# A change to a kernel

A Trainium2 kernel in Tile for eight cores. Each change is traced through the code before it is run; then its result is given, and at the end why.

## The inputs

From the reference program:

~~~python
kernel_name = 'mk_flamingo_gated_d1_seqx_r2_763abb'
~~~

The reference program's inputs, by name, type and shape, before any split over the cores:

~~~text
x: bfloat16 [16, 256, 2048]
ctx_1024: bfloat16 [16, 256, 512]
g_xattn: bfloat16 [1]
g_ffn: bfloat16 [1]
L0_xattn_Wq: bfloat16 [256, 256]
L0_xattn_Wk: bfloat16 [256, 256]
L0_xattn_Wv: bfloat16 [256, 256]
L0_xattn_Wskip: bfloat16 [256, 256]
L0_ffn_lora_A: bfloat16 [8, 16, 2048]
L0_ffn_lora_B: bfloat16 [8, 2048, 16]
L0_ffn_W: bfloat16 [2048, 2048]
L0_ffn_bias: bfloat16 [2048]
L0_ffn_lora_weights: bfloat16 [8]
~~~

## The kernel

This version passes the check below.

~~~python
import concourse.bass as bass
import concourse.tile as tile
from concourse import mybir
from concourse.libnrt import PhysicalAddress, get_dma_mask_from_physical, logical_to_physical_core_id
ALL = ("core_a", "core_b", "hbm")
BF = mybir.dt.bfloat16
F32 = mybir.dt.float32
ACT = mybir.ActivationFunctionType
ALU = mybir.AluOpType
AX = mybir.AxisListType
def input_shard_spec():
    return {
        "x": (ALL, None, None),
        "ctx_1024": (ALL, None, None),
        "L0_ffn_W": (ALL, None),
        "L0_ffn_lora_B": (None, ALL, None),
    }
def _phys(logical, node):
    return logical_to_physical_core_id(logical, node & 1, trn_type="TRN2")
def kernel(tc, ins, outs):
    nc = tc.nc
    out = outs[0]
    x, ctx = ins["x"], ins["ctx_1024"]
    P, N, M, C = 128, 2048, 512, 256
    NT, NCH = N // P, 4
    GROUPS = [list(range(8))]
    LO, HI = 2.0 ** -100, 2.0 ** 100
    from contextlib import ExitStack
    with ExitStack() as st:
        cst = st.enter_context(tc.sbuf_pool(name="cst", bufs=1))
        ps = st.enter_context(tc.psum_pool(name="ps", bufs=2))
        midp, wrkp = tc.sbuf_pool(name="mid", bufs=1), tc.sbuf_pool(name="wrk", bufs=2)
        mid, wrk = midp.__enter__(), wrkp.__enter__()
        early = tc.sbuf_pool(name="early", bufs=1, side="right")
        ear = early.__enter__()
        psep = tc.psum_pool(name="pse", bufs=2)
        pse = psep.__enter__()
        xs = [[cst.tile([P, N], BF, name=f"xs{b}{t}") for t in range(2)] for b in range(2)]
        cx = [mid.tile([P, 2, M], BF, name=f"cx{b}") for b in range(2)]
        wq = ear.tile([P, 4, 2, C], BF, name="wq")
        small = cst.tile([P, 2], BF, name="small")
        Wsh = ear.tile([P, 2, N], BF, name="Wsh")
        la = ear.tile([P, N], BF, name="la")
        lb = ear.tile([P, 2, 8, 16], BF, name="lb")
        lw = ear.tile([8, 1], BF, name="lw")
        bb = cst.tile([P, N], BF, name="bb")
        def wload(eng, i, k):
            eng.dma_start(out=wq[:, i], in_=ins["L0_xattn_" + k][:, :].rearrange("(t p) c -> p t c", p=P))
        nc.gpsimd.dma_start(out=small[:, 0:1], in_=ins["g_xattn"][:].partition_broadcast(P))
        nc.gpsimd.dma_start(out=small[:, 1:2], in_=ins["g_ffn"][:].partition_broadcast(P))
        nc.gpsimd.dma_start(out=lw[:], in_=ins["L0_ffn_lora_weights"][:].rearrange("(n a) -> n a", a=1))
        for k in range(2):
            sl = slice(k * 1024, (k + 1) * 1024)
            nc.sync.dma_start(out=xs[0][0][:, sl], in_=x[0, 0:P, sl])
            nc.scalar.dma_start(out=xs[0][1][:, sl], in_=x[0, P:2 * P, sl])
        wload(nc.sync, 0, "Wq")
        wload(nc.scalar, 1, "Wk")
        nc.scalar.dma_start(out=cx[0][:], in_=ctx[0, :, :].rearrange("(t p) m -> p t m", p=P))
        wload(nc.sync, 2, "Wv")
        wload(nc.sync, 3, "Wskip")
        nc.sync.dma_start(out=Wsh[:], in_=ins["L0_ffn_W"][:, :].rearrange("(t p) n -> p t n", p=P))
        nc.sync.dma_start(out=la[:], in_=ins["L0_ffn_lora_A"][:, :, :].rearrange("n r d -> (n r) d"))
        for t in range(2):
            nc.sync.dma_start(out=lb[:, t], in_=ins["L0_ffn_lora_B"][:, t * P:(t + 1) * P, :].rearrange("n p r -> p n r"))
        nc.sync.dma_start(out=xs[1][0][:], in_=x[1, 0:P, :])
        nc.sync.dma_start(out=cx[1][:], in_=ctx[1, :, :].rearrange("(t p) m -> p t m", p=P))
        nc.sync.dma_start(out=xs[1][1][:], in_=x[1, P:2 * P, :])
        nc.sync.dma_start(out=bb[:], in_=ins["L0_ffn_bias"][:].partition_broadcast(P))
        identf = mid.tile([P, P], F32, name="identf")
        nc.gpsimd.memset(identf[:], 1.0)
        nc.gpsimd.affine_select(out=identf[:], in_=identf[:], compare_op=ALU.is_equal, fill=0.0, base=0,
                                pattern=[[-1, P]], channel_multiplier=1)
        ident = cst.tile([P, P], BF, name="ident")
        nc.gpsimd.tensor_copy(ident[:], identf[:])
        eye2 = mid.tile([P, 2, C], BF, name="eye2")
        nc.gpsimd.memset(eye2[:], 0.0)
        for t in range(2):
            nc.gpsimd.tensor_copy(eye2[:, t, t * P:(t + 1) * P], identf[:])
        nhalf = cst.tile([P, 2], F32, name="nhalf")
        nc.gpsimd.memset(nhalf[:], -0.5)
        onesc = cst.tile([P, 1], BF, name="onesc")
        nc.gpsimd.memset(onesc[:], 1.0)
        VT = [mid.tile([P, 4, C + 2], BF, name=f"VT{b}") for b in range(2)]
        for b in range(2):
            nc.gpsimd.memset(VT[b][:, :, C:C + 2], 1.0)
        th = cst.tile([P, 2], F32, name="th")
        nc.scalar.activation(th[:], nhalf[:], ACT.Exp)
        nc.scalar.activation(th[:], small[:, 0:2], ACT.Tanh)
        tx, tf = th[:, 0:1], th[:, 1:2]
        sel = ear.tile([8, P], BF, name="sel")
        nc.gpsimd.memset(sel[:], 2.0)
        nc.gpsimd.affine_select(out=sel[:], in_=sel[:], compare_op=ALU.is_ge, fill=0.0, base=0,
                                pattern=[[1, P]], channel_multiplier=-16)
        nc.gpsimd.affine_select(out=sel[:], in_=sel[:], compare_op=ALU.is_ge, fill=0.0, base=15,
                                pattern=[[-1, P]], channel_multiplier=16)
        zeros = ear.tile([P, 512], BF, name="zeros")
        nc.vector.memset(zeros[:], 0.0)
        def warm_up():
            pz = ps.tile([P, 512], F32, name="pz", tag="sk")
            for _ in range(12):
                nc.tensor.matmul(pz[:], zeros[:, 0:P], zeros[:], start=True, stop=True)
        AT = mid.tile([P, 2, C], BF, name="AT")
        wvT = mid.tile([P, 2, C], BF, name="wvT")
        wsT = mid.tile([P, 2, C], F32, name="wsT")
        def prep_keys_weight():
            pa = pse.tile([P, 2, 512], F32, name="pa", tag="e")
            for h in range(2):
                for t in range(2):
                    nc.tensor.matmul(pa[:, h, 0:C], wq[:, 1, t, h * P:(h + 1) * P], wq[:, 0, t, :], start=(t == 0), stop=(t == 1))
            nc.scalar.activation(AT[:], pa[:, :, 0:C], ACT.Copy, scale=1.0 / 16.0)
        def prep_weight(i, dst):
            pv = ps.tile([P, 2, C], BF, name="pv", tag="sk")
            for h in range(2):
                for t in range(2):
                    nc.tensor.transpose(pv[:, h, t * P:(t + 1) * P], wq[:, i, t, h * P:(h + 1) * P], ident[:])
            nc.scalar.activation(dst[:], pv[:], ACT.Identity, scale=tx)
        st1 = cst.tile([P, 4, 4, 6], F32, name="st1")
        mv = cst.tile([P, 4, 2], F32, name="mv")
        rr = cst.tile([P, 4], F32, name="rr")
        S = [mid.tile([P, 2, C], BF, name=f"S{b}") for b in range(2)]
        Kr = [mid.tile([P, 2, M], BF, name=f"Kr{b}") for b in range(2)]
        def prep_values(b):
            pv = pse.tile([P, 4, C], F32, name="pvv", tag="e")
            for mt in range(4):
                for h in range(2):
                    nc.tensor.matmul(pv[:, mt, :], cx[b][:, h, mt * P:(mt + 1) * P], wvT[:, h, :], start=(h == 0), stop=(h == 1))
            nc.scalar.copy(VT[b][:, :, 0:C], pv[:])
        def bn(b, t, k):
            nc.vector.bn_stats(st1[:, b * 2 + t, k, :], xs[b][t][:, k * 512:(k + 1) * 512])
        def rstd(b, t):
            i = b * 2 + t
            nc.vector.bn_aggr(mv[:, i, :], st1[:, i, :, :].rearrange("p a b -> p (a b)"))
            nc.vector.tensor_scalar(rr[:, i:i + 1], mv[:, i, 1:2], 1e-5, None, ALU.add)
            nc.gpsimd.tensor_tensor(rr[:, i:i + 1], rr[:, i:i + 1], nhalf[:, 0:1], ALU.pow)
        def centre(b, t):
            i = b * 2 + t
            nc.vector.tensor_scalar(xs[b][t][:], xs[b][t][:], mv[:, i, 0:1], None, ALU.subtract)
        def stats(b, t):
            for k in range(4):
                bn(b, t, k)
            rstd(b, t)
            centre(b, t)
        def prep_keys(b, t):
            i = b * 2 + t
            pk = ps.tile([P, M], F32, name="pk", tag="acc")
            for h in range(2):
                nc.tensor.matmul(pk[:], AT[:, h, t * P:(t + 1) * P], cx[b][:, h, :], start=(h == 0), stop=(h == 1))
            nc.scalar.activation(Kr[b][:, t, :], pk[:], ACT.Identity, scale=rr[:, i:i + 1])
        def prep_skip(b, t):
            i = b * 2 + t
            nc.vector.scalar_tensor_tensor(S[b][:, t, :], wsT[:, t, :], rr[:, i:i + 1], eye2[:, t, :], ALU.mult, ALU.add)
        Wl = mid.tile([P, 7, 8, P], BF, name="Wl")
        WtA = cst.tile([P, 8, 4 * 1024], BF, name="WtA")
        bT = ear.tile([P, C], BF, name="bT")
        sums = ear.tile([P, 3], F32, name="sums")
        nmean = ear.tile([P, 3], F32, name="nmean")
        junk = ear.tile([P, N], BF, name="junk")
        def ffn_sums():
            for t in range(2):
                nc.vector.tensor_scalar(junk[:], Wsh[:, t, :], 1.0, 0.0, ALU.mult, ALU.add, accum_out=sums[:, t:t + 1])
            nc.vector.tensor_scalar(junk[:], la[:], 1.0, 0.0, ALU.mult, ALU.add, accum_out=sums[:, 2:3])
            nc.vector.tensor_scalar(nmean[:], sums[:], 1.0 / N, None, ALU.mult)
        def ffn_centre():
            for t in range(2):
                nc.vector.tensor_scalar(Wsh[:, t, :], Wsh[:, t, :], nmean[:, t:t + 1], None, ALU.subtract)
            return nc.vector.tensor_scalar(la[:], la[:], nmean[:, 2:3], None, ALU.subtract).ins
        def ffn_lora():
            pb = ps.tile([P, C], BF, name="pb", tag="acc")
            for t in range(2):
                nc.tensor.transpose(pb[:, t * P:(t + 1) * P], lb[:, t].rearrange("p n r -> p (n r)"), ident[:])
            pq = ps.tile([P, 1], F32, name="pq", tag="sk")
            nc.tensor.matmul(pq[:], sel[:], lw[:], start=True, stop=True)
            coef = ear.tile([P, 1], F32, name="coef")
            nc.vector.tensor_copy(coef[:], pq[:])
            nc.vector.tensor_scalar(bT[:], pb[:], coef[:], None, ALU.mult)
        def prep_ffn(k0, k1):
            for k in range(k0, k1, 4):
                pw = pse.tile([P, 4, C], F32, name="pw", tag="e")
                for j in range(4):
                    sl = slice((k + j) * P, (k + j + 1) * P)
                    nc.tensor.matmul(pw[:, j, :], la[:, sl], bT[:], start=True, stop=False)
                    for t in range(2):
                        nc.tensor.matmul(pw[:, j, t * P:(t + 1) * P], Wsh[:, t, sl], ident[:], start=False, stop=(t == 1))
                for eng, a in ((nc.scalar.copy, 0), (nc.vector.tensor_copy, 2)):
                    kk = k % 8 + a
                    dst = Wl[:, 0:6:5, kk:kk + 2, :] if k < 8 else Wl[:, 2:4, kk:kk + 2, :]
                    eng(dst.rearrange("p h k o -> p k h o"), pw[:, a:a + 2, :].rearrange("p k (h o) -> p k h o", h=2))
                if k == 4:
                    nc.vector.tensor_tensor(Wl[:, 1], Wl[:, 5], Wl[:, 0], ALU.subtract)
        def block_sums():
            nc.vector.tensor_tensor(Wl[:, 4], Wl[:, 3], Wl[:, 1], ALU.subtract)
            nc.vector.tensor_tensor(Wl[:, 5], Wl[:, 3], Wl[:, 5], ALU.subtract)
            nc.vector.tensor_tensor(Wl[:, 6], Wl[:, 2], Wl[:, 4], ALU.subtract)
        def bias_rows():
            nc.vector.tensor_scalar(bb[:], bb[:], tf, None, ALU.mult)
        x1T = [cst.tile([P, NT, C], BF, name=f"x1T{b}") for b in range(2)]
        cnt = cst.tile([P, 2], F32, name="cnt")
        cntb = cst.tile([P, 2], BF, name="cntb")
        tot = cst.tile([1, 1], F32, name="tot")
        good = cst.tile([1, 1], mybir.dt.int32, name="good")
        RI = [cst.tile([P, NT], F32, name=f"RI{b}") for b in range(2)]
        def scores(b, ch, parts=(0, 1), PT=None):
            if PT is None:
                PT = wrk.tile([P, 4, 512], BF, name="PT")
            for m2 in parts:
                e = pse.tile([P, 2, 512], F32, name="e", tag="e")
                for j in range(2):
                    for h in range(2):
                        nc.tensor.matmul(e[:, j, :], Kr[b][:, h, (2 * m2 + j) * P:(2 * m2 + j + 1) * P],
                                         xs[b][h][:, ch * 512:(ch + 1) * 512], start=(h == 0), stop=(h == 1))
                nc.scalar.activation(PT[:, 2 * m2:2 * m2 + 2, :], e[:], ACT.Exp)
            return PT
        def values(b, ch, PT, halves=(0, 2)):
            late = []
            for j0 in halves:
                sk = ps.tile([P, 2, C], F32, name="sk", tag="sk")
                for j in range(2):
                    sl = slice((ch * 4 + j0 + j) * P, (ch * 4 + j0 + j + 1) * P)
                    for h in range(2):
                        nc.tensor.matmul(sk[:, j, :], xs[b][h][:, sl], S[b][:, h, :], start=(h == 0), stop=(h == 1))
                for j in range(2):
                    nt = ch * 4 + j0 + j
                    acc = ps.tile([P, C + 1], F32, name="acc", tag="acc")
                    for mt in range(4):
                        nc.tensor.matmul(acc[:], PT[:, mt, (j0 + j) * P:(j0 + j + 1) * P], VT[b][:, mt, 0:C + 1],
                                         start=(mt == 0), stop=(mt == 3))
                    nc.vector.reciprocal(RI[b][:, nt:nt + 1], acc[:, C:C + 1])
                    tmp = wrk.tile([P, C], F32, name="tmp")
                    nc.scalar.activation(tmp[:], acc[:, 0:C], ACT.Identity, scale=RI[b][:, nt:nt + 1])
                    if late:
                        late.pop()()
                    late.append(lambda nt=nt, sk=sk[:, j, :], tmp=tmp: nc.vector.tensor_tensor(x1T[b][:, nt, :], sk, tmp[:], ALU.add))
            late.pop()()
        def flag(b):
            a = wrk.tile([P, NT], F32, name="fa")
            nc.vector.tensor_scalar(a[:], RI[b][:], LO, None, ALU.is_ge)
            nc.vector.scalar_tensor_tensor(a[:], RI[b][:], HI, a[:], ALU.is_le, ALU.mult, accum_out=cnt[:, b:b + 1])
        def flags():
            pc = ps.tile([1, 2], F32, name="pc", tag="acc")
            nc.tensor.matmul(pc[:], onesc[:], cntb[:], start=True, stop=True)
            two = wrk.tile([1, 2], F32, name="two")
            nc.vector.tensor_scalar(two[:], pc[:], 1.0, 0.0, ALU.mult, ALU.add, accum_out=tot[:])
            nc.vector.tensor_copy(good[:], tot[:])
        def exact_attention(b):
            for nt in range(NT):
                sl = slice(nt * P, (nt + 1) * P)
                pe = ps.tile([P, M], F32, name="pe", tag="acc")
                for h in range(2):
                    nc.tensor.matmul(pe[:], xs[b][h][:, sl], Kr[b][:, h, :], start=(h == 0), stop=(h == 1))
                nm = wrk.tile([P, 1], F32, name="nm")
                nc.vector.tensor_reduce(nm[:], pe[:], op=ALU.max, axis=AX.X, negate=True)
                p = wrk.tile([P, M], BF, name="p", tag="tmp")
                rs = wrk.tile([P, 1], F32, name="rs")
                nc.scalar.activation(p[:], pe[:], ACT.Exp, bias=nm[:], accum_out=rs[:])
                ri = wrk.tile([P, 1], F32, name="ri")
                nc.vector.reciprocal(ri[:], rs[:])
                nc.vector.tensor_scalar(p[:], p[:], ri[:], None, ALU.mult)
                pt = ps.tile([P, 4, P], BF, name="pt", tag="acc")
                for mt in range(4):
                    nc.tensor.transpose(pt[:, mt, :], p[:, mt * P:(mt + 1) * P], ident[:])
                pts = wrk.tile([P, 4, P], BF, name="pts", tag="tmp")
                nc.vector.tensor_copy(pts[:], pt[:])
                ac = ps.tile([P, C], F32, name="ac", tag="sk")
                for h in range(2):
                    nc.tensor.matmul(ac[:], xs[b][h][:, sl], S[b][:, h, :], start=(h == 0), stop=False)
                for mt in range(4):
                    nc.tensor.matmul(ac[:], pts[:, mt, :], VT[b][:, mt, 0:C], start=False, stop=(mt == 3))
                nc.scalar.copy(x1T[b][:, nt, :], ac[:])
        st2 = cst.tile([P, 4, 4, 6], F32, name="st2")
        mv2 = cst.tile([P, 4, 2], F32, name="mv2")
        s2 = cst.tile([P, 4], F32, name="s2")
        def ln2_units(b, t, ks, pool=ps, tag="acc"):
            i = b * 2 + t
            prs = pool.tile([P, len(ks), 512], BF, name="pr", tag=tag)
            for m, k in enumerate(ks):
                for j in range(4):
                    nc.tensor.transpose(prs[:, m, j * P:(j + 1) * P], x1T[b][:, k * 4 + j, t * P:(t + 1) * P], ident[:])
            for m, k in enumerate(ks):
                nc.vector.bn_stats(st2[:, i, k, :], prs[:, m])
                nc.vector.scalar_tensor_tensor(xs[b][t][:, k * 512:(k + 1) * 512], prs[:, m], mv[:, i, 0:1],
                                               bb[:, k * 512:(k + 1) * 512], ALU.add, ALU.add)
        def ln2_unit(b, t, k):
            ln2_units(b, t, (k,))
        def ln2_scale_a(b, t):
            i = b * 2 + t
            nc.vector.bn_aggr(mv2[:, i, :], st2[:, i, :, :].rearrange("p a b -> p (a b)"))
            nc.vector.tensor_scalar(s2[:, i:i + 1], mv2[:, i, 1:2], 1e-5, None, ALU.add)
            if b:
                nc.scalar.activation(s2[:, i:i + 1], s2[:, i:i + 1], ACT.Sqrt)
                nc.vector.reciprocal(s2[:, i:i + 1], s2[:, i:i + 1])
            else:
                nc.gpsimd.tensor_tensor(s2[:, i:i + 1], s2[:, i:i + 1], nhalf[:, 0:1], ALU.pow)
        def ln2_scale_b(b, t):
            i = b * 2 + t
            nc.vector.tensor_tensor(s2[:, i:i + 1], s2[:, i:i + 1], tf, ALU.mult)
        def ln2_scale(b, t):
            ln2_scale_a(b, t)
            ln2_scale_b(b, t)
        def ln2(b, t):
            for k in range(4):
                ln2_unit(b, t, k)
            ln2_scale(b, t)
        SB = [None, None]
        def sums_1(b):
            h = x1T[b]
            nc.vector.tensor_tensor(SB[b][:, 0], h[:, 0:8, P:C], h[:, 8:16, P:C], ALU.add)
        def sums_2(b):
            h = x1T[b]
            nc.vector.tensor_tensor(SB[b][:, 1], SB[b][:, 0], h[:, 0:8, 0:P], ALU.subtract)
        def sums_12(b):
            sums_1(b)
            sums_2(b)
        def sum_4(b):
            h = x1T[b]
            nc.vector.tensor_tensor(SB[b][:, 2], h[:, 8:16, 0:P], SB[b][:, 1], ALU.subtract)
        def sum_3(b):
            h = x1T[b]
            nc.vector.tensor_tensor(h[:, 0:8, P:C], h[:, 0:8, 0:P], h[:, 0:8, P:C], ALU.subtract)
        lpool = None
        SLOT = {1: 0, 2: 2, 3: 3, 4: 6, 5: 1, 6: 4, 7: 5}
        U = {}
        def left(b, p, kt):
            if p in (3, 5, 6):
                return SB[b][:, {3: 2, 5: 0, 6: 1}[p], kt, :]
            r, hi = {1: (0, 0), 2: (1, 0), 4: (1, 1), 7: (0, 1)}[p]
            return x1T[b][:, 8 * r + kt, hi * P:(hi + 1) * P]
        def product(blk, p):
            b, q0, nq = blk
            pool, tag = {1: (psf, "a"), 2: (ps, "sk"), 5: (psf, "c"), 6: (psf, "a"), 7: (psf, "c"), 3: (ps, "sk"), 4: (psf, "a")}[p]
            bank = pool.tile([P, nq * P], F32, name="fp", tag=tag)
            s0 = SLOT[p]
            W = WtA[:, q0:q0 + nq, s0 * 1024:(s0 + 1) * 1024] if s0 < 4 else WtB[:, q0:q0 + nq, (s0 - 4) * 1024:(s0 - 3) * 1024]
            for kt in range(8):
                nc.tensor.matmul(bank[:], left(b, p, kt), W[:, :, kt * P:(kt + 1) * P], start=(kt == 0), stop=(kt == 7))
            def add(t, h, src, split=False):
                i = b * 2 + t
                o = xs[b][t][:, q0 * C:(q0 + nq) * C].rearrange("p (q h o) -> p h q o", h=2, o=P)[:, h]
                if split and nq > 1:
                    part = (lpool or wrk).tile([P, nq * P], BF, name="part", tag="part" if lpool else "tmp", bufs=3 if lpool else 2)
                    nc.scalar.activation(part[:], src[:], ACT.Identity, scale=s2[:, i:i + 1])
                    nc.vector.tensor_tensor(o, part[:].rearrange("p (q o) -> p q o", o=P), o, ALU.add)
                else:
                    nc.vector.scalar_tensor_tensor(o, src[:].rearrange("p (q o) -> p q o", o=P), s2[:, i:i + 1], o, ALU.mult, ALU.add)
            if p == 1:
                if blk not in U:
                    U[blk] = cst.tile([P, nq * P], F32, name="u", tag="u", bufs=2)
                nc.scalar.copy(U[blk][:], bank[:])
                add(0, 0, U[blk])
            elif p == 2:
                add(0, 0, bank, True)
            elif p == 5:
                add(0, 1, bank, True)
                add(1, 1, bank, True)
            elif p == 6:
                nc.vector.tensor_tensor(U[blk][:], U[blk][:], bank[:], ALU.add)
                add(0, 1, U[blk])
            elif p == 7:
                nc.vector.tensor_tensor(U[blk][:], U[blk][:], bank[:], ALU.add)
                add(1, 1, U[blk])
                add(1, 0, U[blk])
            elif p == 3:
                add(0, 1, bank, True)
            else:
                add(1, 0, bank, True)
        def products(blk, ps_):
            for p in ps_:
                product(blk, p)
        def gather(b, name, pieces, own, lands):
            rows = [out[:, :, :].rearrange("(q b) c n -> b c q n", b=2)[b, t * P:(t + 1) * P] for t in range(2)]
            with tc.collective(replica_groups=GROUPS, shared_outs=[a[:] for a in lands], sems=len(pieces), stream=name) as cc:
                for arm in tc.SwitchCoreId([mybir.EngineType.Pool, mybir.EngineType.SP], n=256):
                    r = arm.logical % 8
                    l0 = arm.logical - r
                    if r:
                        tgt = PhysicalAddress.from_phys(_phys(l0, arm.node_id_4))
                        mask = get_dma_mask_from_physical(arm.pa.phys, tgt.phys)
                        for i, (t, c0, n, to) in enumerate(pieces):
                            cc.remote_dma(to[:, r - 1], xs[b][t][:, c0:c0 + n], remote_sem=cc.sems[i],
                                          pid=tgt.pnc, routing_id=tgt.rid, dma_engine_mask=mask)
                    else:
                        cc.wait_entry_barrier(synchronizes=[a[:] for a in lands])
                        inc = sum(bin(get_dma_mask_from_physical(_phys(l0 + q, arm.node_id_4), arm.pa.phys)).count("1")
                                  for q in range(1, 8))
                        for i, (t, c0, n, to) in enumerate(pieces):
                            for t1, c1, m in own.get(i, ()):
                                nc.sync.dma_start(out=rows[t1][:, 0, c1:c1 + m], in_=xs[b][t1][:, c1:c1 + m])
                            cc.wait_inc(cc.sems[i], inc, acquire=[to])
                            nc.sync.dma_start(out=rows[t][:, 1:8, c0:c0 + n], in_=to)
        PT = [[None] * NCH for _ in range(2)]
        ET = mybir.EngineType
        with tc.manual_schedule(engines={ET.PE, ET.Activation, ET.DVE}):
            warm_up()
            prep_keys_weight()
            prep_weight(2, wvT)
            for k in (0, 1):
                for t in range(2):
                    bn(0, t, 2 * k)
                    bn(0, t, 2 * k + 1)
                    if k:
                        rstd(0, t)
            centre(0, 0)
            centre(0, 1)
            prep_keys(0, 0)
            prep_keys(0, 1)
            prep_values(0)
            prep_weight(3, wsT)
            prep_skip(0, 0)
            prep_skip(0, 1)
            PT[0][0] = scores(0, 0)
            ffn_sums()
            PT[0][1] = scores(0, 1)
            values(0, 0, PT[0][0])
            ffn_lora()
            centred = ffn_centre()
            PT[0][2] = scores(0, 2)
            prep_ffn(0, 16)
        values(0, 1, PT[0][1])
        early.__exit__(None, None, None)
        wtb = st.enter_context(tc.sbuf_pool(name="wtb", bufs=1, side="right"))
        WtB = wtb.tile([P, 8, 3 * 1024], BF, name="WtB")
        def spread(k, a, z, dst):
            return cc.remote_dma_broadcast_einops(dst[:], Wl[:, a:z].rearrange("p s k o -> p (s k o)"), remote_sem=cc.sems[k],
                                                  repeat="R p f -> S p R f")
        with tc.collective(replica_groups=GROUPS, shared_outs=[WtA[:], WtB[:]], sems=2) as cc:
            incs = [spread(0, 0, 4, WtA)]
            with tc.issue_after(centred):
                stats(1, 0)
            PT[0][3] = scores(0, 3)
            values(0, 2, PT[0][2])
            with tc.issue_after(centred):
                stats(1, 1)
            for t in range(2):
                prep_keys(1, t)
                prep_skip(1, t)
            prep_values(1)
            PT[1][0] = scores(1, 0)
            values(0, 3, PT[0][3])
            flag(0)
            block_sums()
            incs.append(spread(1, 4, 7, WtB))
            cc.wait_inc(cc.sems[0], incs[0], acquire=[WtA[:]])
            cc.wait_inc(cc.sems[1], incs[1], acquire=[WtB[:]])
            with tc.issue_after(centred):
                bias_rows()
        SB[0] = cst.tile([P, 3, 8, P], BF, name="SB0")
        units = [(t, k) for t in range(2) for k in range(4)]
        b0 = [(0, 4 * g, 4) for g in range(2)]
        with tc.manual_schedule(engines={ET.PE, ET.Activation, ET.DVE}):
            for ch in range(NCH):
                if ch < 3:
                    ln2_units(0, ch // 2, (0, 1) if ch != 1 else (2, 3), pse, "e")
                    PT[1][ch + 1] = scores(1, ch + 1, (0,))
                if ch == 2:
                    ln2_scale_b(0, 0)
                values(1, ch, PT[1][ch], (0,))
                if ch < 3:
                    scores(1, ch + 1, (1,), PT[1][ch + 1])
                if ch == 0:
                    sums_1(0)
                elif ch == 1:
                    sums_2(0)
                    ln2_scale_a(0, 0)
                elif ch == 2:
                    sum_4(0)
                values(1, ch, PT[1][ch], (2,))
            psep.__exit__(None, None, None)
            psf = st.enter_context(tc.psum_pool(name="psf", bufs=2))
            flag(1)
            nc.vector.tensor_copy(cntb[:], cnt[:])
            product(b0[0], 1)
            flags()
            ln2_units(0, 1, (2, 3))
            ln2_scale_a(0, 1)
            product(b0[0], 2)
            ln2_scale_b(0, 1)
            products(b0[0], (5, 3))
        v = nc.values_load(good[0:1, 0:1], min_val=0, max_val=2 * N)
        with tc.If(v < 2 * N):
            for t in range(2):
                nc.sync.dma_start(out=xs[0][t][:], in_=x[0, t * P:(t + 1) * P, :])
                centre(0, t)
            for b in range(2):
                exact_attention(b)
            ln2(0, 0)
            ln2(0, 1)
            sums_12(0)
            sum_4(0)
            products(b0[0], (1, 2, 5, 3))
        sum_3(0)
        wrkp.__exit__(None, None, None)
        midp.__exit__(None, None, None)
        lpool = st.enter_context(tc.sbuf_pool(name="lpool", bufs=1))
        land = [lpool.tile([P, 7, 512], BF, name=f"land{t}") for t in range(6)]
        SB[1] = SB[0]
        def full(b, g, t, k):
            c0 = 1024 * g
            gather(b, f"g{b}{g}{t}", [(t, c0 + 512 * i, 512, land[k + i][:]) for i in range(2)], {1: [(t, c0, 1024)]}, land[k:k + 2])
        units = [(t, k) for t in range(2) for k in range(4)]
        def with_unit(blk, p):
            product(blk, p)
            ln2_unit(1, *units.pop(0))
            if not units or units[0] == (1, 0):
                ln2_scale(1, 0 if units else 1)
        with_unit(b0[0], 6)
        full(0, 0, 0, 0)
        with_unit(b0[0], 7)
        with_unit(b0[0], 4)
        full(0, 0, 1, 2)
        for p in (1, 2, 6, 5, 3):
            with_unit(b0[1], p)
        full(0, 1, 0, 4)
        sums_12(1)
        product(b0[1], 7)
        sum_4(1)
        sum_3(1)
        product(b0[1], 4)
        tc.no_sync_barrier()
        full(0, 1, 1, 0)
        def tail(name, cuts, used):
            pieces, own = [], {}
            for q, n, k, o in cuts:
                if pieces:
                    own[len(pieces)] = [(t, q0 * C, n0 * C) for t in range(2)]
                pieces += [(t, q * C, n * C, land[k + t][:, :, o:o + n * C]) for t in range(2)]
                q0, n0 = q, n
            own[len(pieces) - 1] = own.get(len(pieces) - 1, []) + [(t, q0 * C, n0 * C) for t in range(2)]
            for q, n, _, _ in cuts:
                products((1, q, n), (1, 2, 6, 5, 3, 7, 4))
            tc.no_sync_barrier()
            gather(1, name, pieces, own, [land[k] for k in used])
        tail("g10", ((0, 2, 2, 0), (2, 2, 4, 0)), (2, 3, 4, 5))
        tail("g11", ((4, 2, 0, 0), (6, 1, 2, 0), (7, 1, 2, 256)), (0, 1, 2, 3))
~~~

## The check

Each version is built for the chip and then run in the instruction-level simulator with its race detector on. The run must end, and the outputs must be finite and agree with the reference within bounds. A version can fail by a data race, a semaphore race, a deadlock, NaN or inf, wrong values, a read of memory that it has not written, or a refusal by the build. The simulator fills memory that was never written with NaN and refuses most reads of bytes that still belong to an earlier tile. Tile gives a tile its slot at its first write; tiles of one tag take their slots in the order in which the code first writes them, while other ready work may be reordered; a deadlock over slots is found when the kernel is built.

## Change 1, to the kernel above

~~~diff
--- before.py
+++ after.py
@@ -260,7 +260,7 @@
                     nc.tensor.transpose(pt[:, mt, :], p[:, mt * P:(mt + 1) * P], ident[:])
                 pts = wrk.tile([P, 4, P], BF, name="pts", tag="tmp")
                 nc.vector.tensor_copy(pts[:], pt[:])
-                ac = ps.tile([P, C], F32, name="ac", tag="sk")
+                ac = psf.tile([P, C], F32, name="ac", tag="a")
                 for h in range(2):
                     nc.tensor.matmul(ac[:], xs[b][h][:, sl], S[b][:, h, :], start=(h == 0), stop=False)
                 for mt in range(4):
@@ -325,13 +325,21 @@
             r, hi = {1: (0, 0), 2: (1, 0), 4: (1, 1), 7: (0, 1)}[p]
             return x1T[b][:, 8 * r + kt, hi * P:(hi + 1) * P]
         def product(blk, p):
+            product_add(blk, p, product_mm(blk, p))
+        def product_mm(blk, p, bank=None, middle=None):
             b, q0, nq = blk
             pool, tag = {1: (psf, "a"), 2: (ps, "sk"), 5: (psf, "c"), 6: (psf, "a"), 7: (psf, "c"), 3: (ps, "sk"), 4: (psf, "a")}[p]
-            bank = pool.tile([P, nq * P], F32, name="fp", tag=tag)
+            if bank is None:
+                bank = pool.tile([P, nq * P], F32, name="fp", tag=tag)
             s0 = SLOT[p]
             W = WtA[:, q0:q0 + nq, s0 * 1024:(s0 + 1) * 1024] if s0 < 4 else WtB[:, q0:q0 + nq, (s0 - 4) * 1024:(s0 - 3) * 1024]
             for kt in range(8):
+                if middle and kt == 4:
+                    middle()
                 nc.tensor.matmul(bank[:], left(b, p, kt), W[:, :, kt * P:(kt + 1) * P], start=(kt == 0), stop=(kt == 7))
+            return bank
+        def product_add(blk, p, bank):
+            b, q0, nq = blk
             def add(t, h, src, split=False):
                 i = b * 2 + t
                 o = xs[b][t][:, q0 * C:(q0 + nq) * C].rearrange("p (q h o) -> p h q o", h=2, o=P)[:, h]
@@ -367,7 +375,7 @@
                 product(blk, p)
         def gather(b, name, pieces, own, lands):
             rows = [out[:, :, :].rearrange("(q b) c n -> b c q n", b=2)[b, t * P:(t + 1) * P] for t in range(2)]
-            with tc.collective(replica_groups=GROUPS, shared_outs=[a[:] for a in lands], sems=len(pieces), stream=name) as cc:
+            with tc.collective(replica_groups=GROUPS, shared_outs=list(lands), sems=len(pieces), stream=name) as cc:
                 for arm in tc.SwitchCoreId([mybir.EngineType.Pool, mybir.EngineType.SP], n=256):
                     r = arm.logical % 8
                     l0 = arm.logical - r
@@ -378,7 +386,7 @@
                             cc.remote_dma(to[:, r - 1], xs[b][t][:, c0:c0 + n], remote_sem=cc.sems[i],
                                           pid=tgt.pnc, routing_id=tgt.rid, dma_engine_mask=mask)
                     else:
-                        cc.wait_entry_barrier(synchronizes=[a[:] for a in lands])
+                        cc.wait_entry_barrier(synchronizes=list(lands))
                         inc = sum(bin(get_dma_mask_from_physical(_phys(l0 + q, arm.node_id_4), arm.pa.phys)).count("1")
                                   for q in range(1, 8))
                         for i, (t, c0, n, to) in enumerate(pieces):
@@ -467,13 +475,9 @@
             psf = st.enter_context(tc.psum_pool(name="psf", bufs=2))
             flag(1)
             nc.vector.tensor_copy(cntb[:], cnt[:])
-            product(b0[0], 1)
-            flags()
-            ln2_units(0, 1, (2, 3))
-            ln2_scale_a(0, 1)
-            product(b0[0], 2)
-            ln2_scale_b(0, 1)
-            products(b0[0], (5, 3))
+            banks = {1: product_mm(b0[0], 1, middle=flags)}
+            for p in (2, 5, 3):
+                banks[p] = product_mm(b0[0], p)
         v = nc.values_load(good[0:1, 0:1], min_val=0, max_val=2 * N)
         with tc.If(v < 2 * N):
             for t in range(2):
@@ -482,10 +486,18 @@
             for b in range(2):
                 exact_attention(b)
             ln2(0, 0)
-            ln2(0, 1)
+            ln2_units(0, 1, (0, 1), ps, "acc")
             sums_12(0)
             sum_4(0)
-            products(b0[0], (1, 2, 5, 3))
+            for p in (1, 2, 5, 3):
+                product_mm(b0[0], p, banks[p])
+        ln2_units(0, 1, (2, 3))
+        ln2_scale_a(0, 1)
+        product_add(b0[0], 1, banks[1])
+        product_add(b0[0], 2, banks[2])
+        ln2_scale_b(0, 1)
+        product_add(b0[0], 5, banks[5])
+        product_add(b0[0], 3, banks[3])
         sum_3(0)
         wrkp.__exit__(None, None, None)
         midp.__exit__(None, None, None)
@@ -494,7 +506,7 @@
         SB[1] = SB[0]
         def full(b, g, t, k):
             c0 = 1024 * g
-            gather(b, f"g{b}{g}{t}", [(t, c0 + 512 * i, 512, land[k + i][:]) for i in range(2)], {1: [(t, c0, 1024)]}, land[k:k + 2])
+            gather(b, f"g{b}{g}{t}", [(t, c0 + 512 * i, 512, land[k + i][:]) for i in range(2)], {1: [(t, c0, 1024)]}, [a[:] for a in land[k:k + 2]])
         units = [(t, k) for t in range(2) for k in range(4)]
         def with_unit(blk, p):
             product(blk, p)
@@ -516,17 +528,22 @@
         product(b0[1], 4)
         tc.no_sync_barrier()
         full(0, 1, 1, 0)
-        def tail(name, cuts, used):
-            pieces, own = [], {}
-            for q, n, k, o in cuts:
+        def tail(name, cuts, lands):
+            pieces, own, used = [], {}, [0, 0]
+            for q, n in cuts:
                 if pieces:
                     own[len(pieces)] = [(t, q0 * C, n0 * C) for t in range(2)]
-                pieces += [(t, q * C, n * C, land[k + t][:, :, o:o + n * C]) for t in range(2)]
+                for t in range(2):
+                    o = used[t]
+                    pieces.append((t, q * C, n * C, lands[t + 2 * (o // 512)][:, :, o % 512:o % 512 + n * C]))
+                    used[t] += n * C
                 q0, n0 = q, n
             own[len(pieces) - 1] = own.get(len(pieces) - 1, []) + [(t, q0 * C, n0 * C) for t in range(2)]
-            for q, n, _, _ in cuts:
+            for q, n in cuts:
                 products((1, q, n), (1, 2, 6, 5, 3, 7, 4))
             tc.no_sync_barrier()
-            gather(1, name, pieces, own, [land[k] for k in used])
-        tail("g10", ((0, 2, 2, 0), (2, 2, 4, 0)), (2, 3, 4, 5))
-        tail("g11", ((4, 2, 0, 0), (6, 1, 2, 0), (7, 1, 2, 256)), (0, 1, 2, 3))
+            gather(1, name, pieces, own, lands)
+        tail("g10", ((0, 2),), [land[k][:] for k in (2, 3)])
+        tail("g11", ((2, 2),), [land[4][:], x1T[0][:].rearrange("p k c -> p (k c)")[:, 0:3584].rearrange("p (q n) -> p q n", q=7)])
+        spent = [WtA[:, q, 0:3584].rearrange("p (q n) -> p q n", q=7) for q in range(4)]
+        tail("g12", ((4, 2), (6, 1), (7, 1)), spent)
~~~

### Trace

1. Hunks in order.
- `exact_attention`: `ac` moves from `ps` tag `sk` to `psf` tag `a`.
- `product` is split into `product_mm` (optional `bank`, and a `middle` hook at kt 4) and `product_add`.
- `gather`: `lands` becomes a list of access patterns instead of tiles.
- Manual block: four `product_mm` calls with `flags` in the middle of the first. The adds and `ln2_units(0, 1, (2, 3))` leave it.
- `If`: `ln2(0, 1)` shrinks to units (0, 1), and products refill the held banks.
- After the `If`: units (2, 3), the scales and four `product_add` calls.
- `full` passes `a[:]`.
- `tail` computes offsets from `used`. g10 uses land 2 and 3, g11 uses land 4 and a view of `x1T[0]`, and g12 uses four views of `WtA`.

2. PSUM total. `ps` has `sk` and `acc`, two slots each, and the largest tile is [P,2,256] F32 = 2048 bytes, one bank. That makes 4 banks. `psf` has `a` and `c`, two slots each, 4 banks. The sum is 8 of 8. `psf` opens after `psep.__exit__`, which gave back 4 banks.

3. Slots held over the `If`. `banks[1]` holds one `a`, `banks[2]` and `banks[3]` hold both `sk`, and `banks[5]` holds one `c`. Does anything in the `If` still ask for `sk`? `pe`, `pt` and the `pr` tiles use `acc`, `ac` now uses `a`, and `product_mm(..., banks[p])` skips the allocation. No request for `sk` remains.

4. `ac` in `a`. Trip 0 takes the second `a` slot. Trip 1 needs one while `banks[1]` is still live, because `product_add` comes after the `If`. Slots come from a free pool, so trip 1 takes the slot that trip 0's `nc.scalar.copy(x1T[b][:, nt, :], ac[:])` frees. The same holds for trips 15 and 31. Only a strict rotation would block, and a free pool does not rotate.

5. Open group across `flags`. The PE issues kt 0..3 into `banks[1]`, then `pc` in an `acc` bank with start=True, then kt 4..7. The Trainium skill's page on PSUM says a first matmul clears written-bits only in its own 2 KiB bank and quadrants. `pc` lies in another bank, so kt 4 still accumulates. `pc` waits for `cntb`, which DVE writes after `flag(1)`. DVE needs nothing from `banks[1]` for that, so there is no cycle.

6. Operands of the early matmuls. p 1 reads x1T[0] rows 0..7 low, and p 2 reads rows 8..15 low. p 5 reads SB 0 (`sums_1` at ch 0), and p 3 reads SB 2 (`sum_4` at ch 2). SLOT for 1, 2, 5, 3 is 0, 2, 1, 3, all below 4, so only `WtA` is read, acquired by `wait_inc`. All are written before the reads.

7. The normal path after the `If`. `ln2_units(0, 1, (2, 3))` transposes x1T[0] rows 8..15 and writes xs[0][1] columns 1024..2047. Units (0, 1) for t=1 ran at ch 2, since `ch // 2` is 1 and ks is (0, 1). st2 therefore has all four k before `bn_aggr`. Is s2 scaled before it is used? Column 0 got `_a` at ch 1 and `_b` at ch 2. Column 1 gets `_a` and then `_b` before `product_add(b0[0], 5, ...)`, whose `add(1, 1, ...)` is its first use. p 1 and p 2 touch only t=0.

8. `sum_3(0)` overwrites x1T rows 0..7 high. Unit (1,(2,3)) reads rows 8..15, and p 7, which uses rows 0..7 high, wants the new value. That is the previous order too.

9. The exact path. xs[0] is reloaded and centred, and attention rewrites x1T for both b. `ln2(0, 0)` redoes st2, xs and s2 column 0 in full. Units (0, 1) redo t=1's first half, and the second half follows outside. Sums are redone, and the four banks are refilled with start=True at kt=0. No add ran before the `If`, so nothing is added twice. `U[blk]` is now created after the `If` only, by `product_add(..., 1, ...)`, before p 6 and p 7 use it.

10. Temporaries. `lpool` is still None at the four adds, so `part` comes from `wrk` tag `tmp`: [P,512] BF = 1024 bytes, the size of `tmp` ([P,256] F32). `wrkp.__exit__` comes after. The bank reads are on ScalarE or VectorE with one PSUM input, which is legal.

11. Is xs[0][0] complete at `full(0, 0, 0, 0)`? Its contributions are p 1, 2, 5, 3 and 6. All precede the gather in the code. t=1 waits for 7 and 4, as `full(0, 0, 1, 2)` does.

12. g10: cuts ((0,2)). Pieces are (0, 0, 512, land2[0:512]) and (1, 0, 512, land3[0:512]); own = {1: both t, columns 0..511}. Two semaphores. Land 2 and 3 were last read by g001's stores on core 0, and both are in `shared_outs` and `synchronizes`.

13. g11: cuts ((2,2)). Columns 512..1023. t=0 goes to land 4. t=1 goes to x1T[0]: 16*256 = 4096 elements, of which 3584 = 7*512 become [P,7,512]. Does anyone read x1T[0] later? The last readers are `product(b0[1], 7)` and `product(b0[1], 4)`; the b=1 products read x1T[1] and the separate tile SB0. The view stands in `shared_outs` and in the barrier's list, so core 0's matmul reads come before peers write.

14. g12: cuts (4,2), (6,1), (7,1). First trip o=0 → lands 0/1 [0:512]. Second, o=512 → lands 2/3 [0:256]. Third, o=768 → 768//512=1 → lands 2/3 [256:512]. The areas are disjoint. own[2] is columns 1024..1535, own[4] is 1536..1791, own[5] is 1792..2047. With g10 and g11, columns 0..2047 are each stored once, own and remote alike. Named semaphores: 8+2+2+6 = 18, equal to the former 8+4+6.

15. Is `WtA` q 0..3 free when peers write? Blocks (1,0,2) and (1,2,2) read q 0..3, and g12's own products read `WtA[:, q0:q0 + nq, ...]` with q 4..7. All were traced before the g12 collective. Each view spans bytes q*8192 to q*8192+7167 of a partition, clear of q 4. The old broadcast into `WtA` was completed by `cc.wait_inc(cc.sems[0], incs[0], acquire=[WtA[:]])` on the receiving core. A slower peer's own `WtA` is not a destination, because only core 0 receives. The builder's handling of a partial view in `shared_outs` is not printed. Earlier `to` slices were already partial views.

16. Space: no SBUF tile is added, and the tags keep their sizes. One more stream name appears; its cost is not printed, and the named semaphores do not grow.

17. Weighing. No fault was followed to a failure. The riskiest new access is the remote write into `WtA` and `x1T[0]`, closed by `shared_outs=list(lands)` with `cc.wait_entry_barrier(synchronizes=list(lands))`. Next is `ac` sharing tag `a` with the held bank, closed by the free pool of slots. The forecast is a pass.

Verdict before the run: it passes the check (chance of passing: 82 in 100).

### Result

The version passed the check.

## Why change 1 passed

A near version deadlocked:

~~~text
concourse.bass_interp.DeadlockException: Deadlock detected!
Tile ac_1007 (needed by I-1008, InstMatmult from kernel.py::265) is waiting for a slot of tag 'sk' of pool 'ps' (bufs=2); all of that tag's slots are held by fp_942, fp_960.
Tile p_1046 (needed by I-1048, InstActivation from kernel.py::254) is waiting for a slot of tag 'tmp' of pool 'wrk' (bufs=2); all of that tag's slots are held by pts_1005, pts_1031.
If the tiles on a line above must be live at the same time, raise bufs= for their tag or give some of them another tag.
Core 0, ins I-1009, InstMatmult from kernel.py::265 deadlocked waiting for instruction I-1008, InstMatmult from kernel.py::265 to start in instruction I-1009
[cut]
~~~

From that version to this one:

~~~diff
--- before.py
+++ after.py
@@ -261,5 +261,5 @@
                 pts = wrk.tile([P, 4, P], BF, name="pts", tag="tmp")
                 nc.vector.tensor_copy(pts[:], pt[:])
-                ac = ps.tile([P, C], F32, name="ac", tag="sk")
+                ac = psf.tile([P, C], F32, name="ac", tag="a")
                 for h in range(2):
                     nc.tensor.matmul(ac[:], xs[b][h][:, sl], S[b][:, h, :], start=(h == 0), stop=False)
~~~

The weakest place is PSUM slot pressure across the `If`. `product_mm` fills `banks` for products 1, 2, 5 and 3 before it, and the readers, the `product_add` calls, stand after it. Products 2 and 3 take both slots of `ps` tag `sk`, product 1 one of the two `a` slots in `psf`, product 5 one of the two `c` slots.

The near version still took `ac` from `ps`, tag `sk`. Its message names that tile: `ac_1007` waits for tag 'sk', "all of that tag's slots are held by fp_942, fp_960". In the table in `product_mm` only products 2 and 3 take tag `sk`, and the calls inside the `If` allocate nothing, so those are their banks; their release needs adds placed after the `If` that is waiting. The second line is likely a consequence: `pts_1005` and `pts_1031` are freed only by the blocked `ac` matmuls, so `p_1046` finds no `tmp` slot.

Here `ac = psf.tile([P, C], F32, name="ac", tag="a")` uses the `a` slot that `banks[1]` leaves free. Each `nc.scalar.copy(x1T[b][:, nt, :], ac[:])` gives it back, so 32 trips pass through one slot. The products repeated in the `If` get `banks[p]` and ask for no slot.

The rule, that a tile needs a free slot of its tag at its first write, comes from the stated check and the message.

The trace in hindsight. The forecast was right. Steps 3 and 4 decided it: no request for `sk` remains inside the `If`, and `ac` cycles through the one free `a` slot. Step 15 is loose where it says that `cc.wait_inc` completed the broadcast into `WtA`: the call only declares the count, and it is this core's later reads and writes of `WtA` that wait for it.

Recounted: 4 + 4 PSUM banks, 8+2+2+6 = 18 semaphores, g12 offsets 0, 512 and 768, and 7168 of each 8192 bytes per `WtA` row.

Step 15 left open how the builder treats partial views in `shared_outs`, and step 16 the cost of one more stream name. The pass settles both for the build and the simulator. A chip was not run.

To carry over. When a change keeps PSUM tiles live across an `If` that itself refills them, as here, count for each tag the slots they hold and check that every tile requested inside the `If` still finds one that is free or freed there.
